# A change to a kernel

A Trainium2 kernel in raw Bass. Each change is traced through the code before it is run; then its result is given, and at the end why.

## The inputs

The reference program's inputs, by name, type and shape:

~~~text
L0_attn_hidden_states: float32 [4, 256, 256]
L0_attn_in_proj_w: float32 [1344, 256]
L0_attn_conv_w: float32 [768, 4]
L0_attn_conv_b: float32 [768]
L0_attn_dt_bias: float32 [64]
L0_attn_A_log: float32 [64]
L0_attn_D: float32 [64]
L0_attn_norm_w: float32 [512]
L0_attn_out_proj_w: float32 [256, 512]
L0_ffn_gate_weight: float32 [32, 256]
L0_ffn_gate_up_proj: float32 [32, 192, 256]
L0_ffn_down_proj: float32 [32, 256, 96]
L0_ffn_similarity: float32 [32, 32]
L1_attn_W_qkvz: float32 [256, 12288]
L1_attn_W_ba: float32 [256, 64]
L1_attn_conv_w: float32 [8192, 4]
L1_attn_dt_bias: float32 [32]
L1_attn_A_log: float32 [32]
L1_attn_norm_w: float32 [128]
L1_attn_W_out: float32 [4096, 256]
L1_ffn_router_weight: float32 [64, 256]
L1_ffn_gate_up_proj: float32 [64, 256, 192]
L1_ffn_down_proj: float32 [64, 96, 256]
~~~

## The kernel

This version passes the check below. Parts that the changes do not touch are left out, as marked.

~~~python
import itertools
from contextlib import ExitStack
import numpy as np
import concourse.bass as bass
from concourse import mybir
F32 = mybir.dt.float32
BF16 = mybir.dt.bfloat16
I32 = mybir.dt.int32
U32 = mybir.dt.uint32
ALU = mybir.AluOpType
ACT = mybir.ActivationFunctionType
AX = mybir.AxisListType
# ... lines 13 to 32 left out
class Memory:
    def __init__(self, nc, ctx):
# ... lines 35 to 43 left out
        self.identb = self.sb("identb", [P, P], BF16)
# ... lines 45 to 47 left out
        self.bank = [ctx.enter_context(nc.psum_tensor(f"bank{k}", [P, 512], F32)) for k in range(8)]
# ... lines 49 to 52 left out
    def keep_busy(self, count, bank=7):
# ... lines 54 to 94 left out
def layernorm(nc, mem, name, out=None):
# ... lines 96 to 100 left out
        root, shift = sb("root", [P, TILES]), sb("shift", [P, TILES])
        by_act = [3, 6, 7]
        by_dve = [i for i in range(TILES) if i not in by_act]
        stage = Stage(nc, name)
        step = Count(stage.sem("step"))
        have_var, have_std, have_shift, x_dve, x_act, xt_psum, xt_copied, stored = (
            stage.sem(n) for n in ("var", "std", "shift", "x_dve", "x_act", "xt_psum", "xt_copied", "stored"))
        def wait_tile(eng, i):
            if i in by_act:
                eng.wait_ge(x_act, by_act.index(i) + 1)
            else:
                eng.wait_ge(x_dve, by_dve.index(i) + 1)
        with nc.Block() as block:
            @block.vector
            def _(dve):
                nc.vector.tensor_scalar(std[:], mv[:, :, 1], LN_EPS, None, ALU.add).then_inc(have_var, 1)
                dve.wait_ge(have_std, 1)
                step.inc(nc.vector.reciprocal(rstd[:], root[:]))
                step.wait(dve)
                nc.vector.scalar_tensor_tensor(out=shift[:], in0=mv[:, :, 0], scalar=-1.0, in1=rstd[:],
                                               op0=ALU.mult, op1=ALU.mult).then_inc(have_shift, 1)
                for i in by_dve:
                    nc.vector.tensor_scalar(mem.X[:, i, :], mem.R[:, i, :], mv[:, i, 0:1], rstd[:, i:i + 1],
                                            ALU.subtract, ALU.mult).then_inc(x_dve, 1)
            @block.scalar
            def _(act):
                act.wait_ge(have_var, 1)
                nc.scalar.activation(root[:], std[:], ACT.Sqrt).then_inc(have_std, 1)
                act.wait_ge(have_shift, 1)
                for i in by_act:
                    nc.scalar.activation(mem.X[:, i, :], mem.R[:, i, :], ACT.Identity, scale=rstd[:, i:i + 1], bias=shift[:, i:i + 1]).then_inc(x_act, 1)
                if out is None:
                    for n in range(KT * TILES // 4):
                        act.wait_ge(xt_psum, n + 1)
                        k, half = n % KT, n // KT
                        nc.scalar.copy(mem.XT[:, k, half * 512:half * 512 + 512], mem.bank[n][:]).then_inc(xt_copied, 1)
                    act.wait_ge(xt_copied, KT * TILES // 4)
            if out is None:
                @block.tensor
                def _(pe):
                    mem.keep_busy(LN_BUSY)
                    for n in range(KT * TILES // 4):
                        k, half = n % KT, n // KT
                        for q in range(4):
                            i = 4 * half + q
                            wait_tile(pe, i)
                            last = nc.tensor.transpose(mem.bank[n][:, q * P:(q + 1) * P],
                                                       mem.X[:, i, k * P:(k + 1) * P], mem.ident)
                        last.then_inc(xt_psum, 1)
            else:
                @block.sync
                def _(sp):
                    o = out.rearrange("(i p) d -> p i d", p=P)
                    for i in range(TILES):
                        wait_tile(sp, i)
                        sp.dma_start(o[:, i, :], mem.X[:, i, :]).then_inc(stored, 16)
                    sp.wait_ge(stored, 16 * TILES)
        stage.close()
A_IN, A_HEADS, A_HD, A_STATE, A_TAPS = 512, 64, 8, 128, 4
A_CONV = A_IN + 2 * A_STATE
A_CT = A_CONV // P
A_CB = A_IN // P
A_PROJ = A_IN + A_CONV + A_HEADS
A_GROUPS = A_HEADS // 4
A_RING = 4
A_ROWS = 27
BF16_BLOCKED = 0xFF62
A_INDICATED = 15
A_SLOT = 160
A_BLOCKED = -3e38
A_TILE_ORDER = (0, 2, 4, 6, 1, 3, 5, 7)
A_UNITS = [(ct, half) for ct in (4, 5, 0, 1, 2, 3) for half in range(2)]
A_GATES = [(cb, half) for half in range(2) for cb in range(A_CB)]
BF16_ONE, BF16_MINUS_ONE = 0x3F80, 0xBF80
def decay_indicator():
    out = np.zeros((A_INDICATED, 4, P), np.uint16)
    for row in range(12):
        out[row, row % 4] = BF16_MINUS_ONE
    for k in range(3):
        out[12 + k, :, 32 * k:32 * k + 32] = BF16_BLOCKED
# ... lines 181 to 188 stand in the diff
        def sb(n, shape, dt=F32):
            return ctx.enter_context(nc.sbuf_tensor(f"a_{n}", shape, dt))
        stage = Stage(nc, "a")
        sem = stage.sem
        bank = mem.bank
        U16 = mybir.dt.uint16
        win = sb("win", [P, KT, A_PROJ])
        wout = sb("wout", [P, A_CB, DM])
        small = sb("small", [P, A_CT * A_TAPS + A_CT + 2 * A_CB])
        convw = small[:, 0:A_CT * A_TAPS].rearrange("p (c w) -> p c w", w=A_TAPS)
        convb = small[:, A_CT * A_TAPS:A_CT * A_TAPS + A_CT]
        normw = small[:, A_CT * A_TAPS + A_CT:A_CT * A_TAPS + A_CT + A_CB]
        dcol = small[:, A_CT * A_TAPS + A_CT + A_CB:]
        rows = sb("rows", [P, 2, A_HEADS])
        cv = sb("cv", [P, A_RING, 512])
        xbc = sb("xbc", [P, A_CT, TOK])
        gate = sb("gate", [P, A_CB, TOK])
        btok = sb("btok", [P, BATCH, A_STATE])
        dt, da = sb("dt", [P, TILES, A_HEADS]), sb("da", [P, TILES, A_HEADS])
        sp1, sp2 = sb("sp1", [P, TILES, A_HEADS]), sb("sp2", [P, TILES, A_HEADS])
        ea = sb("ea", [P, A_HEADS])
        dap = sb("dap", [P, TILES, A_HEADS])
        dawide = sb("dawide", [P, BATCH, A_IN])
        dend = sb("dend", [P, BATCH, A_HEADS])
        gt = sb("gt", [P, TILES, P])
        parts = sb("parts", [P, 3, 512], BF16)
        rest = sb("rest", [P, 512])
        left = sb("left", [P, A_CB, TILES, P], BF16)
        right = sb("right", [P, A_CB, TILES, 4, P], BF16)
        xz = sb("xz", [P, 2, 16 * A_SLOT])
        blocked = sb("blocked", [P, P], BF16)
        xdd = sb("xdd", [P, A_IN])
        state = sb("state", [P, A_IN])
        ebt = sb("ebt", [P, A_CB, P])
        offb = sb("offb", [P, BATCH, A_CB, P])
        wt = sb("wt", [P, A_RING, 4, P])
        xd = sb("xd", [P, 2, A_CB, P])
        hy, sq = (cv[:, k, :].rearrange("p (c t) -> p c t", c=A_CB) for k in range(2))
        ones, half_neg = sb("ones", [P, 1]), sb("half_neg", [P, 1])
        ms, rstd = sb("ms", [P, TILES]), sb("rstd", [P, TILES])
        got_xt, got_x, got_c, got_rows, got_small, got_wout = (
            sem(f"got_{n}") for n in ("xt", "x", "c", "rows", "small", "wout"))
        got_win = [sem(f"got_win{k}") for k in range(3)]
        parts_out, parts_in, ind_in = sem("parts_out"), sem("parts_in"), sem("ind_in")
        stats_made = sem("stats_made")
        mask_made, warm_made = sem("mask_made"), sem("warm_made")
        filled, xz_zero, wout_ready = sem("filled"), sem("xz_zero"), sem("wout_ready")
        dt_psum, soft_in, soft, dt_ready, da_ready = (sem(n) for n in ("dt_psum", "soft_in", "soft", "dt_ready", "da_ready"))
        dap_ready, dawide_ready = sem("dap_ready"), sem("dawide_ready")
        cum_psum, rest_ready, parts_made, dend_psum, dend_ready, dd_ready = (
            sem(n) for n in ("cum_psum", "rest_ready", "parts_made", "dend_psum", "dend_ready", "dd_ready"))
        proj, tap0, tap, conv, silu, gsilu = (sem(n) for n in ("proj", "tap0", "tap", "conv", "silu", "gsilu"))
        btok_psum, btok_ready, g_psum, gt_ready = (sem(n) for n in ("btok_psum", "btok_ready", "g_psum", "gt_ready"))
        d_ready, e_ready, w_ready, y_part, y_used = (sem(n) for n in ("d_ready", "e_ready", "w_ready", "y_part", "y_used"))
        tr_psum, xz_ready, xdd_ready, st_psum, st_copied = (
            sem(n) for n in ("tr_psum", "xz_ready", "xdd_ready", "st_psum", "st_copied"))
        ebt_psum, ebt_ready, off_psum, off_used = (sem(n) for n in ("ebt_psum", "ebt_ready", "off_psum", "off_used"))
        xd_ready, xd_scaled, hg_ready, sq_ready, out_psum, ms_ready, rstd_ready, r_ready = (
            sem(n) for n in ("xd_ready", "xd_scaled", "hg_ready", "sq_ready", "out_psum", "ms_ready", "rstd_ready", "r_ready"))
        G, S, NB = A_GROUPS, TILES, BATCH
        U = len(A_UNITS)
        tile_of = A_TILE_ORDER
        xdone = [sum(t % 2 for t in tile_of[:s]) + s for s in range(S + 1)]
        tok = lambda i: slice(i * P, (i + 1) * P)
# ... lines 253 to 259 stand in the diff
            def _(sp):
                wv = dram["a_win"].rearrange("(k p) n -> p k n", p=P)
                sp.dma_start(mem.XT[:], dram["xT"].rearrange("(k p) t -> p k t", p=P)).then_inc(got_xt, 16)
                sp.dma_start(rows[:], dram["a_rows"].partition_broadcast(P)).then_inc(got_rows, 16)
                sp.dma_start(win[:, :, A_IN:2 * A_IN], wv[:, :, A_IN:2 * A_IN]).then_inc(got_win[1], 16)
                sp.dma_start(win[:, :, 0:A_IN], wv[:, :, 0:A_IN]).then_inc(got_win[2], 16)
                sp.dma_start(mem.X[:], dram["x"].rearrange("(i p) d -> p i d", p=P)).then_inc(got_x, 16)
                sp.dma_start(wout[:], dram["a_wout"].rearrange("(k p) n -> p k n", p=P)).then_inc(got_wout, 16)
                sp.wait_ge(filled, 2)
                for r in range(4):
                    sp.dma_start(right[32 * r + 12:32 * r + A_ROWS, :, :, :, :].rearrange("p c i q t -> p (c i) (q t)").bitcast(U16),
                                 dram["a_ind"].unsqueeze(1).to_broadcast([A_INDICATED, A_CB * TILES, 4 * P])).then_inc(ind_in, 16)
                    sp.dma_start(left[32 * r + 24:32 * r + A_ROWS, :, :, :].rearrange("p c i t -> p (c i) t").bitcast(U16),
                                 dram["blocks"].unsqueeze(1).to_broadcast([3, A_CB * TILES, P])).then_inc(ind_in, 16)
                cs = dram["a_cum"]
                sp.wait_ge(parts_made, 3)
                for k in range(3):
                    for odd in range(2):
                        dst = cs[k].rearrange("h (b o t) -> h b o t", o=2, t=P)[:, :, odd, :]
                        sp.dma_start(dst, parts[64 * odd:64 * odd + 64, k, :].rearrange("p (b t) -> p b t", b=BATCH)).then_inc(parts_out, 16)
                sp.wait_ge(parts_out, 16 * 6)
                for r in range(4):
                    src = cs.rearrange("k (r q c) n -> r k q (c n)", r=4, q=4)[r]
                    sp.dma_start(left[32 * r + 12:32 * r + 24, :, :, :].rearrange("p c i t -> p (c i t)"), src).then_inc(parts_in, 16)
                    for q in range(4):
                        src = cs.rearrange("k (r q c) (i t) -> r q k (c i) t", r=4, q=4, t=P)[r, q]
                        sp.dma_start(right[32 * r + 3 * q:32 * r + 3 * q + 3, :, :, q, :].rearrange("p c i t -> p (c i) t"),
                                     src).then_inc(parts_in, 16)
                sp.wait_ge(ind_in, 16 * 8)
                sp.wait_ge(parts_in, 16 * 20)
                sp.wait_ge(got_wout, 16)
            @block.tensor
            def _(pe):
                pe.wait_ge(warm_made, 1)
                mem.keep_busy(LOAD_BUSY)
                pe.wait_ge(got_xt, 16)
                pe.wait_ge(got_win[0], 16)
                for i in range(TILES):
                    for k in range(KT):
                        last = nc.tensor.matmul(bank[6][:, i * A_HEADS:(i + 1) * A_HEADS], mem.XT[:, k, tok(i)],
                                                win[:, k, A_PROJ - A_HEADS:], start=k == 0, stop=k == KT - 1)
                last.then_inc(dt_psum, 1)
                def project(n, col):
                    half = (A_UNITS + A_GATES)[n][1]
                    if A_RING <= n < U + A_RING:
                        pe.wait_ge(conv, n - A_RING + 1)
                    elif n >= U + A_RING:
                        pe.wait_ge(gsilu, n - U - A_RING + 1)
                    for k in range(KT):
                        last = nc.tensor.matmul(bank[n % A_RING][:], win[:, k, col:col + P],
                                                mem.XT[:, k, half * 512:half * 512 + 512], start=k == 0, stop=k == KT - 1)
                    last.then_inc(proj, 1)
                for n in range(4):
                    project(n, A_IN + A_UNITS[n][0] * P)
                pe.wait_ge(got_c, 16)
                pe.wait_ge(dap_ready, 4)
                for i in range(TILES):
                    odd = i % 2
                    last = nc.tensor.matmul(bank[7][64 * odd:64 * odd + 64, tok(i // 2)], dap[:, i, :], mem.incl, start=True, stop=True)
                last.then_inc(cum_psum, 1)
                nc.tensor.matmul(bank[4][:, 0:NB * A_HEADS], mem.later,
                                 da[:].rearrange("p (b o) h -> p b o h", o=2)[:, :, 0, :], start=True, stop=True).then_inc(dend_psum, 1)
                pe.wait_ge(got_win[1], 16)
                for n in range(4, U):
                    project(n, A_IN + A_UNITS[n][0] * P)
                pe.wait_ge(silu, 4)
                for b in range(NB):
                    last = nc.tensor.transpose(bank[5][:, tok(b)], xbc[:, 4, b * SEQ:b * SEQ + P], mem.ident)
                last.then_inc(btok_psum, 1)
                pe.wait_ge(parts_made, 3)
                for n in range(2):
                    for q in range(4):
                        i = 4 * n + q
                        last = nc.tensor.matmul(bank[6 + n][:, tok(q)], xbc[:, 4, tok(i)], xbc[:, 5, tok(i)], start=True, stop=True)
                    last.then_inc(g_psum, 1)
                pe.wait_ge(got_win[2], 16)
                for n in range(U, U + len(A_GATES)):
                    project(n, A_GATES[n - U][0] * P)
                def decay(at):
                    s, g = divmod(at, G)
                    cb, r = divmod(g, 4)
                    strip = slice(32 * r, 32 * r + A_ROWS)
# ... lines 342 to 348 stand in the diff
                    cb, r = divmod(g, 4)
                    u = s % 2
                    for q in range(4):
                        base = (4 * cb + q) * A_SLOT + 32 * r
                        last = nc.tensor.matmul(bank[4 + u][32 * q:32 * q + 32, tok(cb)], xz[:, u, base:base + 32],
                                                wt[:, at % A_RING, q, :], start=r == 0, stop=r == 3)
                    last.then_inc(y_part, 1)
                def turn(s):
                    for c in range(A_CB):
                        last = nc.tensor.transpose(bank[7][:, tok(c)], xbc[:, c, tok(tile_of[s])], mem.ident)
                    last.then_inc(tr_psum, 1)
                def project_out(s):
                    pe.wait_ge(hg_ready, s + 1)
                    pe.wait_ge(sq_ready, s + 1)
                    if s:
                        pe.wait_ge(r_ready, s)
                    for c in range(A_CB):
                        last = nc.tensor.matmul(summed(s), sq[:, c, :], ones[:], start=c == 0, stop=c == A_CB - 1)
                    if s == S - 1:
                        last.then_inc(sum_psum, 1)
                    for c in range(A_CB):
                        last = nc.tensor.matmul(bank[6][:, 0:DM], gate[:, c, tok(tile_of[s])], wout[:, c, :], start=c == 0, stop=c == A_CB - 1)
                    last.then_inc(out_psum, 1)
                pe.wait_ge(gt_ready, 2)
                pe.wait_ge(silu, U)
                turn(0)
                pe.wait_ge(mask_made, 1)
                pe.wait_ge(ind_in, 16 * 8)
                pe.wait_ge(parts_in, 16 * 20)
                for at in range(A_RING):
                    pe.wait_ge(gsilu, A_RING + at + 1)
                    decay(at)
                mem.keep_busy(LOOP_BUSY, bank=6)
                pe.wait_ge(dend_ready, 1)
                pe.wait_ge(btok_ready, 1)
                pe.wait_ge(wout_ready, 1)
                pe.wait_ge(xz_ready, 1)
                for s in range(S):
                    b = s
                    for g in range(G):
                        at = s * G + g
                        pe.wait_ge(w_ready, at + 1)
                        if at + A_RING < S * G:
                            decay(at + A_RING)
                        if g == 0 and s >= 2:
                            pe.wait_ge(y_used, s - 1)
                        heads(at)
                        if s < NB and g == 1:
                            pe.wait_ge(xdd_ready, s + 1)
                            nc.tensor.matmul(bank[7][:], btok[:, b, :], xdd[:], start=True, stop=True).then_inc(st_psum, 1)
                        if s < NB and g == 4:
                            pe.wait_ge(st_copied, s + 1)
                            pe.wait_ge(dawide_ready, b + 1)
                            for c in range(A_CB):
                                last = nc.tensor.matmul(bank[7][:, tok(c)], dawide[:, b, tok(c)], mem.incl, start=True, stop=True)
                            last.then_inc(ebt_psum, 1)
                        if s < NB and g == 7:
                            pe.wait_ge(ebt_ready, s + 1)
                            for c in range(A_CB):
                                last = nc.tensor.matmul(bank[7][:, tok(c)], state[:, tok(c)], xbc[:, 5, tok(2 * b + 1)], start=True, stop=True)
                            last.then_inc(off_psum, 1)
                        if s and g == 8:
                            project_out(s - 1)
                        if s + 1 < S and g == 10:
                            if s < NB:
                                pe.wait_ge(off_used, s + 1)
                            else:
                                pe.wait_ge(xz_ready, s + 1)
                            turn(s + 1)
                    if s + 1 < S:
                        pe.wait_ge(xz_ready, s + 2)
                pe.wait_ge(r_ready, S - 1)
                mem.keep_busy(LOOP_BUSY, bank=6)
                project_out(S - 1)
            @block.scalar
            def _(act):
                wv = dram["a_win"].rearrange("(k p) n -> p k n", p=P)
                act.dma_start(win[:, :, 2 * A_IN:], wv[:, :, 2 * A_IN:]).then_inc(got_win[0], 16)
                act.dma_start(small[:], dram["a_small"]).then_inc(got_small, 16)
                act.dma_start(mem.consts[:], dram["consts"]).then_inc(got_c, 16)
                def first_tap(n):
                    ct = A_UNITS[n][0]
                    act.wait_ge(proj, n + 1)
                    if n >= A_RING:
                        act.wait_ge(silu, n - A_RING + 1)
                    nc.scalar.activation(cv[:, n % A_RING, :], bank[n % A_RING][:], ACT.Copy,
                                         scale=convw[:, ct, A_TAPS - 1:A_TAPS]).then_inc(tap0, 1)
                def silu_unit(n):
                    ct, half = A_UNITS[n]
                    act.wait_ge(conv, n + 1)
                    nc.scalar.activation(xbc[:, ct, half * 512:half * 512 + 512], cv[:, n % A_RING, :], ACT.Silu,
# ... lines 440 to 454 left out
                for n in range(U, U + len(A_GATES)):
                    cb, half = A_GATES[n - U]
                    act.wait_ge(proj, n + 1)
                    nc.scalar.activation(gate[:, cb, half * 512:half * 512 + 512], bank[n % A_RING][:], ACT.Silu).then_inc(gsilu, 1)
# ... lines 459 to 465 left out
                for s in range(S):
                    for g in range(G):
                        at = s * G + g
                        act.wait_ge(d_ready, at + 1)
                        nc.scalar.activation(bank[at % A_RING][:], bank[at % A_RING][:], ACT.Exp).then_inc(e_ready, 1)
# ... lines 471 to 475 left out
                        if s < NB and g == 7:
# ... lines 477 to 479 left out
                            nc.scalar.activation(ebt[:], four(bank[7][:]), ACT.Exp).then_inc(ebt_ready, 1)
# ... lines 481 to 484 left out
            def _(pool):
# ... lines 486 to 494 left out
                for b in range(NB):
                    nc.gpsimd.tensor_copy(dawide[:, b, :].rearrange("p (h e) -> p h e", e=A_HD),
                                          da[:, 2 * b + 1, :].unsqueeze(2).to_broadcast([P, A_HEADS, A_HD])).then_inc(dawide_ready, 1)
# ... lines 498 to 500 left out
                nc.gpsimd.tensor_tensor(wout[:], wout[:], normw.unsqueeze(2).to_broadcast([P, A_CB, DM]), ALU.mult).then_inc(wout_ready, 1)
# ... lines 502 to 510 left out
                for s in range(S):
# ... lines 512 to 514 left out
                    ins = nc.gpsimd.tensor_tensor(xd[:, u, :, :], xbc[:, 0:A_CB, tok(i)], dcol.unsqueeze(2).to_broadcast([P, A_CB, P]), ALU.mult)
# ... lines 516 to 527 left out
            def _(dve):
# ... lines 529 to 531 left out
                def taps(n):
                    ct = A_UNITS[n][0]
                    acc, src = batches(cv[:, n % A_RING, :]), batches(bank[n % A_RING][:])
# ... lines 535 to 545 left out
                nc.vector.tensor_tensor(sp1[:], z, rows[:, 0, :].unsqueeze(1).to_broadcast([P, TILES, A_HEADS]), ALU.add).then_inc(dt_ready, 1)
# ... lines 547 to 553 left out
                nc.vector.scalar_tensor_tensor(out=da[:], in0=dt[:], scalar=-1.0, in1=ea[:].unsqueeze(1).to_broadcast([P, TILES, A_HEADS]),
# ... lines 555 to 565 left out
                nc.vector.tensor_copy(mem.identb[:], mem.ident)
                nc.vector.tensor_scalar(blocked[:], mem.later, A_BLOCKED, None, ALU.mult).then_inc(mask_made, 1)
# ... lines 568 to 571 left out
                for n in range(2):
                    dve.wait_ge(g_psum, n + 1)
                    nc.vector.tensor_tensor(gt[:, 4 * n:4 * n + 4, :], four(bank[6 + n][:]),
                                            mem.incl.unsqueeze(1).to_broadcast([P, 4, P]), ALU.mult).then_inc(gt_ready, 1)
# ... lines 576 to 580 left out
                def spread_heads(s):
# ... lines 582 to 584 left out
                    if s < NB:
                        if s:
                            dve.wait_ge(st_psum, s)
                        nc.vector.tensor_tensor(xdd[:].rearrange("p (h e) -> p h e", e=A_HD), bank[7][:].rearrange("p (h e) -> p h e", e=A_HD),
                                                dend[:, i // 2, :].unsqueeze(2).to_broadcast([P, A_HEADS, A_HD]), ALU.mult).then_inc(xdd_ready, 1)
# ... lines 590 to 592 left out
                    by = dt[:, i, :].rearrange("p (m r) -> p m r", r=4).unsqueeze(3).to_broadcast([P, 16, 4, A_HD])
                    nc.vector.tensor_tensor(out, src, by, ALU.mult).then_inc(xz_ready, 1)
                def add_skip(s):
# ... lines 596 to 600 left out
                    nc.vector.tensor_tensor(hy, four(bank[4 + u][:]), xd[:, u, :, :], ALU.add).then_inc(y_used, 1)
# ... lines 602 to 615 left out
                for s in range(S):
                    i = tile_of[s]
                    for g in range(G):
                        at = s * G + g
                        dve.wait_ge(e_ready, at + 1)
                        if at >= A_RING:
                            dve.wait_ge(y_part, at - A_RING + 1)
                        nc.vector.tensor_tensor(wt[:, at % A_RING, :, :], four(bank[at % A_RING][:]),
                                                gt[:, i, :].unsqueeze(1).to_broadcast([P, 4, P]), ALU.mult).then_inc(w_ready, 1)
                        if s and g == 2:
                            add_skip(s - 1)
                        if s < NB and g == 9:
                            dve.wait_ge(off_psum, s + 1)
                            dve.wait_ge(ebt_ready, s + 1)
                            nc.vector.tensor_tensor(offb[:, s, :, :], four(bank[7][:]), ebt[:], ALU.mult).then_inc(off_used, 1)
# ... lines 631 to 663 left out
def rerouted_experts(nc, mem, dram):
    with ExitStack() as ctx:
# ... lines 666 to 669 left out
        bank = mem.bank
# ... lines 671 to 706 left out
        tokens = lambda h: slice(h * 512, (h + 1) * 512)
# ... lines 708 to 710 left out
        with nc.Block() as block:
            @block.sync
            def _(sp):
# ... lines 714 to 726 left out
                for u, (h, g) in enumerate(UNITS):
                    until(sp, h_ready, B_BLK * (u - B_CW + 1))
                    for b in range(B_BLK):
                        for e, r0, r1 in packed_pieces(b):
                            row = dram["cw_t"][B_GROUP * g + e:B_GROUP * g + e + 1, tokens(h)]
                            sp.dma_start(cwb[r0:r1, u % B_CW, b, :], row.to_broadcast([r1 - r0, 512])).then_inc(got_cwb[u % B_CW], 16)
# ... lines 733 to 841 left out
            def _(dve):
# ... lines 843 to 856 left out
                wide = lambda ap, n: ap.unsqueeze(2).to_broadcast([P, ap.shape[1], n])
# ... lines 858 to 882 left out
                nc.vector.tensor_tensor(oh[:], iota[:].unsqueeze(1).to_broadcast([P, TILES * B_TOP, B_E]),
# ... lines 884 to 891 left out
                for i in range(TILES):
# ... lines 893 to 895 left out
                    do(nc.vector.tensor_tensor(prod[:].rearrange("p (s k) e -> p s k e", s=B_SEC),
                                               rs[:, i, :, :].unsqueeze(2).to_broadcast([P, B_SEC, B_PRIM, B_E]),
                                               oh4[:, i, 0:B_PRIM, :].unsqueeze(1).to_broadcast([P, B_SEC, B_PRIM, B_E]), ALU.mult))
# ... lines 899 to 963 left out
def gated_delta(nc, mem, dram):
    with ExitStack() as ctx:
# ... lines 966 to 970 left out
        bank = mem.bank
# ... lines 972 to 976 left out
        blocked, inclb = sb("blocked", [P, 4, P], BF16), sb("inclb", [P, P], BF16)
# ... lines 978 to 993 left out
        def load_cum(sp, j, s, again=True):
            if again:
                sp.wait_ge(d_ready[1], 2 * j - 2)
            for k in range(6):
                src = dram["c_cum"][j, :, k, :]
                sp.dma_start(right[5 * k:5 * k + 1, s, :, :].rearrange("p g (q t) -> p (g q) t", q=4),
                             src.unsqueeze(0)).then_inc(got_cum[s], 16)
# ... lines 1001 to 1046 left out
        quads = [slice(32 * k, 32 * k + 32) for k in range(4)]
        low, high = slice(0, 64), slice(64, 128)
        halves = ((quads[0], quads[1]), (quads[2], quads[3]))
        four = lambda ap: ap.rearrange("p (q t) -> p q t", q=4)
        eight = lambda ap: ap.rearrange("p (q t) -> p q t", q=8)
        tile = lambda a: slice(a * P, (a + 1) * P)
        wide = lambda ap, n: ap.unsqueeze(2).to_broadcast([P, ap.shape[1], n])
# ... lines 1054 to 1166 left out
        def pe_solve(pe, k, t):
            s, p, h, j = t.s, t.p, t.h, t.j
            A, B = bank[4 + 2 * p], bank[5 + 2 * p]
            bcol = lambda q: slice(q * 32, (q + 1) * 32)
            if k == "mg":
# ... lines 1172 to 1174 left out
                for x, out in enumerate((A, B)):
                    nc.tensor.matmul(out[:], mem.identb[:], blocked[:].rearrange("p q t -> p (q t)"), start=True, stop=False)
# ... lines 1177 to 1251 left out
        def pool_solve(pool, k, t):
            p, h, j = t.p, t.h, t.j
            if k in ("pm0", "pm1"):
# ... lines 1255 to 1259 left out
                nc.gpsimd.tensor_tensor(by_tile(pm), by_tile(ex), gr[:, 2 * x:2 * x + 2, 0:1, :].to_broadcast([P, 2, C_R, P]),
                                        ALU.mult).then_inc(p_ready[p], 1)
        def act_solve(act, k, t):
            s, p, h, j = t.s, t.p, t.h, t.j
            A, B = bank[4 + 2 * p], bank[5 + 2 * p]
            if k == "mg":
                until(act, p_ready[p], 2 * j)
                until(act, u_ready[p], 2 * j)
                for x, src in enumerate((A, B)):
                    act.wait_ge(d_ready[p], 2 * j + x + 1)
                    nc.scalar.activation(ex[:, p, 4 * x:4 * x + 4, :], four(src[:]), ACT.Exp).then_inc(e_ready[p], 1)
# ... lines 1271 to 1295 left out
        def dve_solve(dve, k, t):
# ... lines 1297 to 1299 left out
            by_chunk = lambda ap, c: ap.rearrange("p (b c) r -> p b c r", c=2)[:, :, c, :].unsqueeze(3).to_broadcast([P, 2, C_R, C_D])
# ... lines 1301 to 1311 left out
            elif k == "tb":
                dve.wait_ge(u_ready[p], 2 * j + 2)
                for x in quads:
                    last = nc.vector.tensor_tensor(tb[x, p, :, :], up[x, p, :, x],
                                                   mem.level[0][x].unsqueeze(1).to_broadcast([32, 8, 32]), ALU.mult)
                last.then_inc(off_ready[p], 1)
            elif k == "tr":
                dve.wait_ge(off_ready[p], j + 1)
                nc.vector.tensor_tensor(tb[:, p, :, :], tb[:, p, :, :], mem.ident32.unsqueeze(1).to_broadcast([P, 8, 32]),
# ... lines 1321 to 1323 left out
            elif k[0] == "a":
                lv = k[1]
                dve.wait_ge(a_ready[p], LV * j + lv)
                if lv < IN_BLOCK:
                    last = nc.vector.tensor_tensor(nb[:, p, :, :], eight(A[:, 0:256]),
                                                   mem.level[lv].unsqueeze(1).to_broadcast([P, 8, 32]), ALU.mult)
# ... lines 1330 to 1352 left out
            elif k == "y0":
                dve.wait_ge(y_ready[p], 2 * j + 1)
                nc.vector.tensor_tensor(pair(yt[:, p, :, :]), pair(four(A[:])), wre[:, s, p, :, :].unsqueeze(3).to_broadcast([P, 2, C_R, C_D]),
                                        ALU.mult).then_inc(yt_ready[p], 1)
                nc.vector.tensor_tensor(pair(yh[:, p, 0, :, :]), pair(four(A[:])), by_chunk(wgt[:, s, p, :, :], 0), ALU.mult).then_inc(yh_ready[p], 1)
            elif k == "y1":
                dve.wait_ge(y_ready[p], 2 * j + 2)
                nc.vector.tensor_tensor(pair(yh[:, p, 1, :, :]), pair(four(A[:])), by_chunk(wgt[:, s, p, :, :], 1), ALU.mult).then_inc(yh_ready[p], 1)
# ... lines 1361 to 1367 left out
            elif k == "o1":
# ... lines 1369 to 1371 left out
                nc.vector.tensor_tensor(os_[:, p, :, :].rearrange("p (b c r) d -> p b c r d", c=2, r=C_R)[:, :, 1, :, :],
                                        pair(four(A[:])), pair(qe[:, p, :, :]), ALU.add).then_inc(os1_ready[p], 1)
# ... lines 1374 to 1476 left out
        with nc.Block() as block:
            @block.sync
            def _(sp):
# ... lines 1480 to 1488 left out
                for s in range(2):
                    sp.dma_start(right[0:C_ROWS, s, :, :].bitcast(U16),
                                 dram["c_ind"].unsqueeze(1).to_broadcast([C_ROWS, 4, 512])).then_inc(got_ind, 16)
# ... lines 1492 to 1521 left out
            def pe_sums(pe):
                pe.wait_ge(g_made, 2)
                for f in range(2):
                    half = slice(f * P, (f + 1) * P)
# ... lines 1526 to 1560 left out
            def _(dve):
# ... lines 1562 to 1566 left out
                nc.vector.tensor_scalar(blocked[:], mem.later.unsqueeze(1).to_broadcast([P, 4, P]), C_BLOCKED, None, ALU.mult)
# ... lines 1568 to 1614 left out
def capacity_experts(nc, mem, dram):
    with ExitStack() as ctx:
# ... lines 1617 to 1620 left out
        bank = mem.bank
# ... lines 1622 to 1664 left out
        with nc.Block() as block:
            @block.sync
            def _(sp):
# ... lines 1668 to 1675 left out
                sp.dma_start(rows(sums[1]), zero[:].unsqueeze(1).to_broadcast([P, TILES, DM])).then_inc(sums_out, 16)
# ... lines 1677 to 1683 left out
                for n in range(4):
                    pair = slice(2 * n, 2 * n + 2)
# ... lines 1686 to 1780 left out
            def _(dve):
                wide = lambda ap, n: ap.unsqueeze(2).to_broadcast([P, ap.shape[1], n])
# ... lines 1783 to 1790 left out
                for c, what in ((1, pos[:, 0:1]), (2, onesb[:, 0:1])):
                    nc.vector.tensor_copy(tab[:, :, :, c].rearrange("p i e -> p (i e)"), what.to_broadcast([P, TILES * D_E])).then_inc(consts, 1)
# ... lines 1793 to 1821 left out
                def lists(e):
                    g = e // D_GROUP
                    until(dve, lists_done, e - S_RING + 1)
                    nc.vector.tensor_tensor(slot[:, e % S_RING, :, :], iotab[:].unsqueeze(1).to_broadcast([P, TILES, D_CAP]),
                                            placeb[:, :, e:e + 1].to_broadcast([P, TILES, D_CAP]), ALU.is_equal).then_inc(slot_ready, 1)
                    if e % D_GROUP == D_GROUP - 1:
                        found = fnd[:].rearrange("p (q c) -> p q c", c=D_TAB)
                        mine = slice(g * D_GROUP, (g + 1) * D_GROUP)
# ... lines 1830 to 1843 left out
                for n in range(4):
                    pair = slice(2 * n, 2 * n + 2)
# ... lines 1846 to 1882 left out
        mem = Memory(nc, ctx)
# ... lines 1884 to 1904 left out
~~~

## The check

Each version is built for the chip and then run in the instruction-level simulator with its race detector on. The run must end, and the outputs must be finite and agree with the reference within bounds. A version can fail by a data race, a semaphore race, a deadlock, NaN or inf, wrong values, a read of memory that it has not written, or a refusal by the build. The simulator fills memory that was never written with NaN and refuses most reads of bytes that still belong to an earlier tile. The race detector takes semaphore waits and drains, with what follows from them, as order. Queue order serves between TensorE's matmuls and transposes, except in the row-tile case below; on another engine it does not order a compute instruction's write after an earlier compute instruction's read, whatever the distance. It also counts as data races, when nothing orders them, two engines on one PSUM bank and 32-partition quadrant, reads included; two matmuls from different row tiles of one tiling mode into one bank and quadrant; and two Pool instructions in which different Q7 cores both read or both write the same 16 partitions, the cores being counted from each operand's start partition. A wait on an engine's compute instruction covers its earlier compute instructions. Most reads of SBUF or PSUM bytes last written under another tensor's name are refused, padding included.

## Change 1, to the kernel above

~~~diff
--- before.py
+++ after.py
@@ -181,8 +181,8 @@
     return out.reshape(A_INDICATED, 4 * P)
 def later_blocks():
     out = np.zeros((3, P), np.uint16)
-    for k in range(3):
-        out[k, 32 * k + 32:] = BF16_ONE
+    for k in range(2):
+        out[k, 64:] = BF16_ONE
     return out
 def mamba(nc, mem, dram):
     with ExitStack() as ctx:
@@ -253,7 +253,7 @@
         four = lambda ap: ap.rearrange("p (q t) -> p q t", q=4)
         sum_psum = sem("sum_psum")
         summed = lambda s: bank[7][:, 0:1] if s == S - 1 else bank[6][:, DM:DM + 1]
-        diagonal = [slice(32 * k, 32 * k + 32) for k in range(4)]
+        diagonal = [slice(64 * k, 64 * k + 64) for k in range(2)]
         batches = lambda ap: ap.rearrange("p (b t) -> p b t", b=2)
         with nc.Block() as block:
             @block.sync
@@ -342,7 +342,7 @@
                     nc.tensor.matmul(bank[at % A_RING][:], left[strip, cb, tile_of[s], :],
                                      right[strip, cb, tile_of[s], :, :].rearrange("p q t -> p (q t)"), start=True, stop=False)
                     for x in diagonal:
-                        last = nc.tensor.matmul(four(bank[at % A_RING][:])[x, :, x], mem.identb[x, x], blocked[x, x].unsqueeze(1).to_broadcast([32, 4, 32]), start=False, stop=True)
+                        last = nc.tensor.matmul(four(bank[at % A_RING][:])[x, :, x], mem.identb[x, x], blocked[x, x].unsqueeze(1).to_broadcast([64, 4, 64]), start=False, stop=True)
                     last.then_inc(d_ready, 1)
                 def heads(at):
                     s, g = divmod(at, G)
~~~

### Trace

1. The hunks in order.
- `later_blocks`: still returns (3, P) uint16. Rows 0 and 1 now hold ones from column 64 on, and row 2 is all zero. It plainly supplies the constant that `dram["blocks"]` carries into `left` rows 32r+24 to 32r+26; the host line is left out.
- `diagonal`: four slices of 32 become two slices of 64.
- `decay`: the broadcast becomes [64, 4, 64]. It touches `mem.identb`, `blocked`, banks 0 to 3 and the `last` that carries `d_ready`.

2. What do the rank-3 rows block now? `decay_indicator` row 12+k holds 0xFF62 on columns 32k to 32k+31 of each q, for k = 0, 1, 2. It lands in `right` rows 32r+24+k, opposite `left` rows 32r+24+k. Output [m, q, t] therefore gains blocks[k, m] times ind[k, t].
- k=0: t in 0..31, m in 64..127.
- k=1: t in 32..63, m in 64..127.
- k=2: a zero row times 0xFF62. That pattern has exponent field 0xFE, so it is finite, about -3.0e38; the product is zero and not NaN.
Together they cover t < 64 with m >= 64.

3. Does the diagonal cover the rest? The pairs with m > t left over lie in 0..63 by 0..63 or in 64..127 by 64..127. `blocked` is `mem.later` times -3e38 over the full [P, P]. Is `later` full rather than made of 32-blocks? The `dend` matmul uses `mem.later` as stationary over 128 partitions to sum what follows each position across the tile, so it is the full strict triangle. Its orientation is [m, t] with m > t. The product `identb[x, x].T @ blocked[x, x]` returns `blocked[x, x]` itself, as it did for each 32 block.
For instance, m=40, t=10 was blocked by row k=0 and is now inside slice 0; m=100, t=70 was blocked by row k=2 and is now in slice 1. Both remain blocked.

4. Is any pair blocked twice, or a permitted one blocked? The row term needs m >= 64 and t < 64, and the diagonal needs both in one half, so the regions are disjoint and -3e38 is added once. Pairs with m <= t get zero. The Exp therefore gives 0 for blocked pairs, and the multiply by `gt`, already masked by `incl`, meets no inf.

5. Shapes. `four(bank)[x, :, x]` is [64, 4, 64], 256 fp32 columns with a stride of 128 between q, all inside one 2 KiB bank. Stationary is [64, 64] bf16 and moving is [64, 4, 64] bf16. Start partitions are 0 and 64 for operands and output alike. The Trainium skill's advanced-details page states that the array can be tiled to 64×64, so tiles (0,0) and (64,64) are legal.

6. Accumulation bits. For at=0 the opening matmul has M=128 and N=512 with `start=True`, so it clears and then sets bits over all four quadrants and 512 columns of bank 0. The two followers use `start=False` and add. The Trainium skill's PSUM page says a matmul without `first_mm` adds where the bit is set; every addressed element has it. The same holds for at=66 (bank 2) and at=127 (bank 3).

7. Is there a row-tile conflict? The opener contracts 27 rows at 32r with 128 columns out, a 32×128 mode; the followers are 64×64. These are different tiling modes, so the check's one-mode clause does not join them. Between the two followers, k=0 writes quadrants 0 and 1 while k=1 writes quadrants 2 and 3, so no bank and quadrant is shared. The neighbouring `heads` writes banks 4 and 5, and the next `decay` uses the next ring bank.

8. Does `d_ready` still cover everything? It sits on the second follower. Matmuls start and complete in program order on TensorE, so one increment per `decay` covers all three writes. ScalarE waits `d_ready >= at + 1`, at most 128, and the count per call stays one. Reuse of bank at%4 follows `w_ready >= at + 1` before `decay(at + 4)`, untouched.

9. Are operands written first? `identb` is copied just before `blocked`, whose instruction raises `mask_made`; the check lets that wait cover earlier DVE work. PE waits `mask_made` 1, `ind_in` 128 and `parts_in` 320 before the first decay. The larger reads stay inside the same [P, P] tensors. Both DMA shapes remain [3, 32, 128].

10. Weighing. No fault was found. The riskiest new access is the 64×64 follower over quadrants just written by a 32-row tile; the distinct tiling mode and the opener's `start=True` over all 128 partitions close it. Whether omitted code also reads `dram["blocks"]` is not visible. The forecast is a pass.

Verdict before the run: it passes the check (chance of passing: 90 in 100).

### Result

The version passed the check.

## Why change 1 passed

A near version produced NaN or inf:

~~~text
NonfiniteError: bank0 has 8192 nonfinite elements, 12.5%
~~~

From that version to this one:

~~~diff
--- before.py
+++ after.py
@@ -182,6 +182,6 @@
 def later_blocks():
     out = np.zeros((3, P), np.uint16)
-    for k in range(3):
-        out[k, 32 * k + 32:] = BF16_ONE
+    for k in range(2):
+        out[k, 64:] = BF16_ONE
     return out
 def mamba(nc, mem, dram):
~~~

The place where it could most easily have broken is the overlap between the row mask and the diagonal mask. Each adds about -3e38 to the same fp32 sum, and two of them, about -6e38, exceed fp32's finite range of about 3.4e38.

The line that keeps them apart is `out[k, 64:] = BF16_ONE` under `for k in range(2)`. The row terms then cover only t 0..63 with m 64..127. The slices `slice(64 * k, 64 * k + 64)` cover m > t inside each half.

The near version kept `out[k, 32 * k + 32:] = BF16_ONE` for three rows. Row 0 also blocked t 0..31, m 32..63, and row 2 blocked t 64..95, m 96..127; both blocks lie wholly inside the new diagonal slices. That is 2 × 32 × 32 = 2048 pairs, times 4 heads = 8192 elements. Of bank0's 128 × 512 = 65536 that is 12.5%, exactly the message's count. The message names no instruction; likely it is ScalarE's Exp at `at` = 0, which reads all of bank 0 after the diagonal matmuls of `decay(0)`, whose sum became -inf. The rule comes from the code's arithmetic and is confirmed by the message.

On a chip. No chip run of this version is shown, and a pass in the simulator leaves that open.

The trace in hindsight. The forecast was right. Step 4 decided it: "the regions are disjoint and -3e38 is added once"; steps 2 and 3 supply the ranges and show that no pair is left unblocked. Recounted: `d_ready` reaches 8 × 16 = 128, `ind_in` 8 × 16 = 128, `parts_in` 20 × 16 = 320, and each follower writes 4 × 64 = 256 columns. Step 3 infers the full triangle of `mem.later` from its use in the `dend` matmul, and step 1 infers that `later_blocks` feeds `dram["blocks"]`; the deciding lines are left out. The pass supports both, and the near version's 8192 elements fit them exactly. It also settles, for the check only, step 7's reading of the tiling modes.

To carry over. When the block size of an additive mask split between two matmul terms changes, list the index ranges of both terms and check that every blocked pair is covered exactly once; two finite values near -3e38 overflow fp32 when both land on one element.
